# A change to a kernel

A Trainium2 kernel in raw Bass. Each change is traced through the code before it is run; then its result is given, and at the end why.

## The inputs

From the reference program:

~~~python
kernel_name = 'mk_xattn_ffn_d1_seqx_r4_2b2fab'
~~~

The reference program's inputs, by name, type and shape:

~~~text
x: float32 [16, 128, 256]
ctx_1024: float32 [16, 128, 256]
mask_Bx1x1xS2_ik0: int32 [16, 1, 1, 128]
mask_1x1xSxS2_ik0: int32 [1, 1, 128, 128]
L0_xattn_Wq: float32 [256, 256]
L0_xattn_bq: float32 [256]
L0_xattn_Wk: float32 [256, 256]
L0_xattn_bk: float32 [256]
L0_xattn_Wv: float32 [256, 256]
L0_xattn_bv: float32 [256]
L0_ffn_Ws1: float32 [256, 1024]
L0_ffn_bs1: float32 [1024]
L0_ffn_Ws2: float32 [512, 256]
L0_ffn_bs2: float32 [256]
L0_ffn_We1: float32 [12, 256, 1536]
L0_ffn_be1: float32 [12, 1536]
L0_ffn_We2: float32 [12, 768, 256]
L0_ffn_be2: float32 [12, 256]
L0_ffn_Wr: float32 [256, 12]
L0_ffn_br: float32 [12]
~~~

## The kernel

This version passes the check below. Parts that the changes do not touch are left out, as marked.

~~~python
import concourse.bass as bass
from concourse import mybir
P = 128
B, S, D = 16, 128, 256
H, HD = 16, 16
N = B * S
PAIRS = B // 2
E = 12
HR, HS = 3 * D, 2 * D
KC = D // P
TAU = 1.5
EPS = 1e-5
FILL = -1e30
TILES = N // P
SLOTS = (2 * N + (P - 1) * E + (E - 2)) // P
RING = 3
W1R, W2R = KC * 2 * HR, (HR // P) * D
W1S, W2S = KC * 2 * HS, (HS // P) * D
SLOT_W = 2 * (W1R + W2R)
VW = 2 * HD
ROWS = E + 2
SHARED_ROW, V_ROW = E, E + 1
C_ID, C_UP = 0, P
C_LOQ = 2 * P
C_LOB = C_LOQ + 1
C_ROW = C_LOB + 1
C_RANK = C_ROW + 1
C_SLOT = C_RANK + E
C_STEP = C_SLOT + SLOTS
C_ALL = C_STEP + E - 1
def build(nc, x_d, ctx_d, pad_d, sub_d, wq_d, wk_d, wv_d, bq_d, bk_d, bias_d, tab_d, ws1_d, ws2_d, w1_d,
# ... lines 32 to 34 left out
    ALU, ACT, AX = mybir.AluOpType, mybir.ActivationFunctionType, mybir.AxisListType
    vec, act, pool, pe_ = nc.vector, nc.scalar, nc.gpsimd, nc.tensor
    xn2_dram = nc.dram_tensor("xn2_dram", (N, D), f32, kind="Internal").ap()
    rows_in = nc.dram_tensor("rows_in", (SLOTS * P, D), f32, kind="Internal").ap()
    rows_out = nc.dram_tensor("rows_out", (SLOTS * P, D), f32, kind="Internal").ap()
    at = [((nc.sbuf_base + 63) // 64) * 64]
    def size(shape, dt):
        n = 1
        for k in shape[1:]:
            n *= k
        return n * (2 if dt == bf16 else 4)
    offset_of = {}
    def put(name, shape, dt, where=at):
        t = nc.alloc_sbuf_tensor_at(name, shape, dt, offset=where[0])
        offset_of[name] = where[0]
        where[0] += (size(shape, dt) + 31) // 32 * 32
        return t
# ... lines 52 to 88 left out
    ring_at = at[0] - RING * SLOT_W * 4
# ... lines 90 to 103 left out
    low = [ring_at]
    wqh = put("wqh", [P, KC, 512], f32r, low)
    wql = put("wql", [P, KC, 512], f32r, low)
    wkh = put("wkh", [P, KC, 512], f32r, low)
    wkl = put("wkl", [P, KC, 512], f32r, low)
    wvh = put("wvh", [P, KC, D], f32r, low)
    wvl = put("wvl", [P, KC, D], f32r, low)
    aTh = [put(f"aTh{i}", [P, KC, 256], f32r, low) for i in range(2)]
    aTl = [put(f"aTl{i}", [P, KC, 256], f32r, low) for i in range(2)]
    q_st = [put(f"q_st{i}", [P, 4, 256], f32r, low) for i in range(2)]
    k_hi = [put(f"k_hi{i}", [P, 4, 256], f32r, low) for i in range(2)]
    k_lo = [put(f"k_lo{i}", [P, 4, 256], f32r, low) for i in range(2)]
    v_sb = [put(f"v_sb{i}", [P, 2, H, VW], f32, low) for i in range(2)]
    prob = [put(f"prob{i}", [P, 2, 4, P], f32, low) for i in range(2)]
    probT = put("probT", [P, 2, 4, P], f32, low)
    assert low[0] <= ring_at + 2 * SLOT_W * 4, low[0] - ring_at - 2 * SLOT_W * 4
    wk1 = [work_at[0]]
    xn1 = put("xn1", [P, 2, D], f32, wk1)
    q_cut = put("q_cut", [P, 4, 256], f32r, wk1)
    bqs = put("bqs", [P, 4], f32, wk1)
    bqc = put("bqc", [P, 4], f32, wk1)
# ... lines 125 to 137 left out
    wq_raw = put("wq_raw", [P, KC, 512], f32, pro)
    wk_raw = put("wk_raw", [P, KC, 512], f32, pro)
    wv_raw = put("wv_raw", [P, KC, D], f32, pro)
# ... lines 141 to 172 left out
    ps_s = nc.alloc_psum_tensor("ps_s", [P, 4, 512], f32)
    ps_t = nc.alloc_psum_tensor("ps_t", [P, 2, 512], f32)
    ps_o = nc.alloc_psum_tensor("ps_o", [P, 512], f32)
    ps_x = nc.alloc_psum_tensor("ps_x", [P, 512], f32)
    step_bank = [ps_x[:, :], ps_t[:, 1, :]]
    def sem(name):
        return nc.alloc_semaphore(name)
    const_in, x_in, x_rest_in, ctx_in, wq_in, wk_in, wv_in = map(sem, (
        "const_in", "x_in", "x_rest_in", "ctx_in", "wq_in", "wk_in", "wv_in"))
    bias_in, mask_in, misc_in, zero_out, shared_in = map(sem, (
        "bias_in", "mask_in", "misc_in", "zero_out", "shared_in"))
    consts_ready, masks_ready, w_hi, w_ready, bias_cut_done, bias_ready = map(sem, (
        "consts_ready", "masks_ready", "w_hi", "w_ready", "bias_cut_done", "bias_ready"))
    scores_ready, shifted, maxed, exp_done, pt_ready, pt_copied, pv_done, normed = map(sem, (
        "scores_ready", "shifted", "maxed", "exp_done", "pt_ready", "pt_copied", "pv_done", "normed"))
# ... lines 188 to 192 left out
    xb_ready, xb_hi, xb_free, ln1_var, ln1_rs, ln2_var, ln2_rs, xn1_ready, xn2_ready, xn2_saved = map(sem, (
        "xb_ready", "xb_hi", "xb_free", "ln1_var", "ln1_rs", "ln2_var", "ln2_rs", "xn1_ready",
        "xn2_ready", "xn2_saved"))
# ... lines 196 to 210 left out
    ht_lo = [sem("ht_lo0"), sem("ht_lo1")]
    y_ready, y_done, shared_bias_in, sel_down_ready = map(sem, (
        "y_ready", "y_done", "shared_bias_in", "sel_down_ready"))
    raw1_in, raw2_in, conv_hi, converted = map(sem, ("raw1_in", "raw2_in", "conv_hi", "converted"))
    gathered = [sem(f"gathered{t}") for t in range(TILES)]
    combined, stored = sem("combined"), sem("stored")
    PLAN = [["cT", "xT", "k0"], ["v", "k1"], ["r", "q0"], ["q1", "l"]]
    PROJ = [s for unit in PLAN for s in unit if s not in "rl"]
    HI = [s for s in PROJ if s != "v"]
    def steps(n, first, last):
        return [s for s in PLAN[n] if (s not in "rl" or not first) and (s in "rl" or not last)]
    def before(p, n, k, first, last):
        base = len(PROJ) if first else 9 * p + 5
        return base + sum(len(steps(m, first, last)) for m in range(n)) + k
    def index_of(s, p, first, last):
        n = [s in unit for unit in PLAN].index(True)
        return before(p, n, steps(n, first, last).index(s), first, last)
    def each_pair(eng, body):
        body(0, 0, True, False)
        with eng.Fori(0, (PAIRS - 4) // 2) as i:
            body(i * 2 + 1, 1, False, False)
            body(i * 2 + 2, 0, False, False)
        body(PAIRS - 3, 1, False, False)
        body(PAIRS - 2, 0, False, False)
        body(PAIRS - 1, 1, False, True)
    UNITS = 4 * PAIRS
    BACK = 5
    FRONT = TILES - BACK
    B0 = FRONT + SLOTS
    BACK_PLACE = E % RING
    ROUTED_IN = 2
    RANKS_AT = 256
    PAIR_STEPS_END = 9 * (PAIRS - 1) + 5 + 2
    block = nc.Block()
    with block:
        @block.sync
        def _(sp):
            sp.dma_start(x_all[:, 0:2 * D].rearrange("p (t d) -> p t d", d=D),
                         x_d[0:2 * P, :].rearrange("(t p) d -> p t d", p=P)).then_inc(x_in, 16)
            sp.dma_start(cbuf[:, :, :], ctx_d[0:2 * P, :].rearrange("(t p) d -> p t d", p=P)).then_inc(ctx_in, 16)
            sp.dma_start(wk_raw[:, :, :], wk_d.rearrange("(c p) n -> p c n", p=P)).then_inc(wk_in, 16)
            sp.dma_start(wv_raw[:, :, :], wv_d.rearrange("(c p) n -> p c n", p=P)).then_inc(wv_in, 16)
            sp.dma_start(wq_raw[:, :, :], wq_d.rearrange("(c p) n -> p c n", p=P)).then_inc(wq_in, 16)
            sp.dma_start(sub_b[:, :], sub_d).then_inc(mask_in, 16)
            sp.dma_start(pad_b[:, :], pad_d.partition_broadcast(P)).then_inc(mask_in, 16)
            sp.dma_start(x_all[:, 2 * D:].rearrange("p (t d) -> p t d", d=D),
                         x_d[2 * P:, :].rearrange("(t p) d -> p t d", p=P)).then_inc(x_rest_in, 16)
            sp.dma_start(wr[:, :, :], wr_d.rearrange("(c p) n -> p c n", p=P)).then_inc(router_in, 16)
            sp.dma_start(br[:, :], br_d.partition_broadcast(P)).then_inc(router_in, 16)
            def load_ctx(pp):
                sp.dma_start(cbuf[:, :, :], ctx_d[bass.ds(pp * 2 * P, 2 * P), :]
                             .rearrange("(t p) d -> p t d", p=P)).then_inc(ctx_in, 16)
            sp.wait_ge(xb_ready, PROJ.index("cT") + 1)
            load_ctx(1)
            sp.wait_ge(w_ready, 3)
            sp.dma_start(stage1[:, 0:W1S].rearrange("p (c n) -> p c n", c=KC),
                         ws1_d.rearrange("(c p) n -> p c n", p=P)).then_inc(shared_in, 16)
# ... lines 268 to 274 left out
            def save_xn2(q):
                sp.wait_ge(xn2_ready, q + 1)
                sp.dma_start(xn2_all[:, bass.ds(q * 2 * D, 2 * D)], xn2p[:, :, :].rearrange("p t d -> p (t d)")).then_inc(xn2_saved, 16)
                sp.dma_start(xn2_dram[bass.ds(q * 2 * P, 2 * P), :].rearrange("(t p) d -> p t d", p=P),
                             xn2p[:, :, :]).then_inc(xn2_saved, 16)
            def load_row(src, t, s, par):
                if not (isinstance(t, int) and t < 2):
                    sp.wait_ge(xt_ready, t - 1)
                sp.dma_start(xrow[:, par, :], src[bass.ds(s * P, P), :]).then_inc(xrow_in[par], 16)
            def pair(p, par, first, last):
                if not last:
                    sp.wait_ge(xb_ready, index_of("cT", p, first, last) + 1)
                    load_ctx(p + 2)
                if not first:
                    save_xn2(p - 1)
# ... lines 290 to 307 left out
            def store_y(s, par):
                sp.wait_ge(y_done, FRONT + s + 1)
                sp.dma_start(rows_out[bass.ds(s * P, P), :], y_row[:, par, :]).then_inc(y_out[par], 16)
            def load_slot(s, par):
                load_row(rows_in, s + FRONT, s, (par + FRONT) % 2)
# ... lines 313 to 329 left out
        def _(pe):
            def transposes(dst, src, n):
                for c in range(KC):
                    for b in range(n):
                        last = pe_.transpose(dst[:, (c * n + b) * P:(c * n + b + 1) * P],
                                             src[:, b, c * P:(c + 1) * P], ident)
                return last
            def step(s, pp, par, idx, bank):
                if not (isinstance(idx, int) and idx < 2):
                    pe.wait_ge(xb_free, idx - 1)
                ps = step_bank[bank]
                if s == "xT":
                    pe.wait_ge(xn1_ready, pp + 1)
                    last = transposes(ps, xn1, 2)
                elif s == "cT":
                    pe.wait_ge(ctx_in, 16 * (pp + 1))
                    last = transposes(ps, cbuf, 2)
                elif s[0] in "qk":
                    wh, wl, a = (wqh, wql, 0) if s[0] == "q" else (wkh, wkl, 1)
                    for gg in range(2):
                        cols = slice((2 * int(s[1]) + gg) * P, (2 * int(s[1]) + gg + 1) * P)
                        n = 0
                        for w, t in ((wh, aTh), (wh, aTl), (wl, aTh)):
                            for c in range(KC):
                                last = pe_.matmul(ps[:, gg * 256:(gg + 1) * 256], w[:, c, cols], t[a][:, c, :],
                                                  start=n == 0, stop=n == 5)
                                n += 1
                else:
                    for b in range(2):
                        n = 0
                        for t, w in ((aTh, wvh), (aTh, wvl), (aTl, wvh)):
                            for c in range(KC):
                                pe_.matmul(ps[:, b * D:(b + 1) * D], t[1][:, c, b * P:(b + 1) * P], w[:, c, :],
                                           start=n == 0, stop=False)
                                n += 1
                        last = pe_.matmul(ps[:, b * D:(b + 1) * D], sel_v[:, :], bias_tab[:, :],
                                          start=False, stop=True)
                last.then_inc(xb_ready, 1)
            def router(s, q, idx, bank):
                pe.wait_ge(xb_free, idx - (0 if isinstance(idx, int) and idx == PAIR_STEPS_END + 1 else 1))
                ps = step_bank[bank]
                if s == "r":
                    pe.wait_ge(xn2_ready, q + 1)
                    last = transposes(ps, xn2p, 2)
                else:
                    for b in range(2):
                        for c in range(KC):
                            last = pe_.matmul(ps[:, b * E:(b + 1) * E], xn2T[:, c, b * P:(b + 1) * P], wr[:, c, :],
                                              start=c == 0, stop=c == KC - 1)
                last.then_inc(xb_ready, 1)
            def scores(p, par, n):
                b, u = n // 2, n % 2
                U = p * 4 + n
                if not (isinstance(p, int) and p == 0 and n < 2):
                    pe.wait_ge(shifted, U - 1)
                for jj in range(2):
                    j = 2 * u + jj
                    pe_.matmul(ps_s[:, j, :].rearrange("p (g t) -> p g t", g=4), ident_b[:, :],
                               mask_b[:, bass.ds(p * 2 + b, 1), :].broadcast_to([P, 4, P]), start=True, stop=False)
                for g in range(4):
                    for k in (k_hi, k_lo):
                        for j in (2 * u, 2 * u + 1):
                            last = pe_.matmul(ps_s[:, j, g * P:(g + 1) * P],
                                              q_st[par][32 * j:32 * j + 32, g, b * P:(b + 1) * P],
                                              k[par][32 * j:32 * j + 32, g, b * P:(b + 1) * P],
                                              start=False, stop=g == 3 and k is k_lo)
                last.then_inc(scores_ready, 1)
            def prob_transposes(U, n, jj):
                pe.wait_ge(exp_done, U + 1)
                if not (isinstance(U, int) and U == 0 and jj == 0):
                    pe.wait_ge(pt_copied, 2 * U + jj)
                for g in range(4):
                    last = pe_.transpose(ps_t[:, 0, g * P:(g + 1) * P], prob[n % 2][:, jj, g, :], ident)
                last.then_inc(pt_ready, 1)
            def values(U, n, par, batch):
                b, u = n // 2, n % 2
                pe.wait_ge(pt_copied, 2 * U + 2)
                if u == 0 and not (isinstance(batch, int) and batch == 0):
                    pe.wait_ge(normed, batch)
                for g in range(4):
                    for jj in range(2):
                        h = 4 * g + 2 * u + jj
                        j = 2 * u + jj
                        last = pe_.matmul(ps_o[32 * j:32 * j + VW, g * P:(g + 1) * P], v_sb[par][:, b, h, :],
                                          probT[:, jj, g, :], start=True, stop=True)
                        if g == 3:
                            last.then_inc(pv_done, 1)
            def out_transposes(batch):
                pe.wait_ge(ot_copied, batch + 1)
                for g in range(4):
                    last = pe_.transpose(ps_o[:, g * P:(g + 1) * P], outT[:, g * P:(g + 1) * P], ident)
                last.then_inc(ot_ready, 1)
            pe.wait_ge(const_in, 16)
            for k, s in enumerate(PROJ):
                if s == "xT":
                    pe.wait_ge(idents_ready, 1)
                if s == "k0":
                    pe.wait_ge(w_ready, 1)
                if s == "v":
                    pe.wait_ge(w_ready, 2)
                    pe.wait_ge(bias_ready, 1)
                if s == "q0":
                    pe.wait_ge(w_ready, 3)
                step(s, 0, 0, k, k % 2)
            pe.wait_ge(masks_ready, 1)
            pe.wait_ge(v_ones, 2)
            pe.wait_ge(router_in, 32)
            def pair(p, par, first, last):
                for n in range(4):
                    if n == 0:
                        pe.wait_ge(xb_free, before(p, 0, 0, first, last))
                    scores(p, par, n)
                    rest = list(enumerate(steps(n, first, last)))
                    prev = not (first and n == 0)
                    pn, ppar, pbatch = (n - 1) % 4, par if n else 1 - par, p * 2 + (n - 1) // 2
                    def next_step():
                        if rest:
                            k, st = rest.pop(0)
                            idx, bank = before(p, n, k, first, last), before(par, n, k, first, last) % 2
                            if st in ("r", "l"):
                                router(st, p - 1, idx, bank)
                            else:
                                step(st, p + 1, 1 - par, idx, bank)
                    if prev:
                        prob_transposes(p * 4 + n - 1, pn, 0)
                    next_step()
                    if prev:
                        prob_transposes(p * 4 + n - 1, pn, 1)
                    next_step()
                    if prev:
                        values(p * 4 + n - 1, pn, ppar, pbatch)
                    next_step()
                    if n % 2 == 0 and prev:
                        out_transposes(pbatch)
            each_pair(pe, pair)
            def up(t, s, u, routed, place):
                half_w = (HR if routed else HS) // 2
                w1 = W1R if routed else W1S
                full = 2 * (HR if routed else HS)
                if u == 0:
                    pe.wait_ge(xt_lo, t + 1)
                if not (isinstance(t, int) and t == 0):
                    pe.wait_ge(hid_done[u], t)
                for part in range(2):
                    out = ps_s[:, 2 * u + part, 0:half_w]
                    lo_col = part * (full // 2) + u * half_w
                    n = 0
                    for x, off in ((xTh, 0), (xTh, w1), (xTl, 0)):
                        for c in range(KC):
                            a = off + c * full + lo_col
                            last = pe_.matmul(out, x[:, c, :], weights(place, a, half_w), start=n == 0, stop=n == 5)
                            n += 1
                last.then_inc(up_ready[u], 1)
            def weights(place, a, width):
                return ring[:, bass.ds(place, 1), a:a + width].rearrange("p o n -> p (o n)")
            def hid_transposes(t, u, routed):
                nch = (HR if routed else HS) // 2 // P
                pe.wait_ge(hid_done[u], t + 1)
                if not (isinstance(t, int) and t == 0):
                    pe.wait_ge(ht_lo[u], t)
                for c in range(nch):
                    last = pe_.transpose(ps_t[:, u, c * P:(c + 1) * P], ag[u][:, 0, c * P:(c + 1) * P], ident)
                last.then_inc(ht_ready[u], 1)
            def x_transposes(t, par, turn):
                pe.wait_ge(xrow_in[par], (turn + 1) * 16)
                if not (isinstance(t, int) and t == 0):
                    pe.wait_ge(xt_lo, t)
                for c in range(KC):
                    last = pe_.transpose(ps_x[:, c * P:(c + 1) * P], xrow[:, par, c * P:(c + 1) * P], ident)
                last.then_inc(xt_ready, 1)
# ... lines 500 to 519 left out
            def ranks():
# ... lines 521 to 532 left out
                last.then_inc(ranks_ready, 1)
            def tile(t, s, routed, place, prev, prev_routed=None, last=False, par=None, turn=None):
                if prev is not None:
                    hid_transposes(t - 1, 0, prev_routed)
# ... lines 537 to 546 left out
            def ring_place(s):
                return pe.value_load(tab_ring[0:1, bass.ds(s, 1)], min_val=0, max_val=RING - 1)
            def expert_ready(s):
                need = pe.value_load(tab_need[0:1, bass.ds(s, 1)], min_val=2, max_val=E + 1)
                pe.wait_ge(converted, need)
            SH = RING - 1
            TURN_S, TURN = 4, 6
            assert PAIR_STEPS_END % 2 == 0
            prob_transposes(UNITS - 1, 3, 0)
            pe.wait_ge(xb_free, PAIR_STEPS_END - 1)
            x_transposes(0, 0, 0)
            prob_transposes(UNITS - 1, 3, 1)
            values(UNITS - 1, 3, 1, B - 1)
            pe.wait_ge(converted, 1)
            pe.wait_ge(shifted, UNITS)
            up(0, 0, 0, False, SH)
            out_transposes(B - 1)
            up(0, 0, 1, False, SH)
            router("r", PAIRS - 1, PAIR_STEPS_END, 0)
            router("l", PAIRS - 1, PAIR_STEPS_END + 1, 1)
            x_transposes(1, 1, 0)
            pe.wait_ge(xb_free, PAIR_STEPS_END + 2)
            for s in range(1, ROUTED_IN + 1):
                tile(s, s, False, SH, SH, False)
# ... lines 571 to 603 left out
        def _(sc):
            sc.dma_start(const[:, :], const_d).then_inc(const_in, 16)
            sc.dma_start(bias_raw[:, :], tab_d).then_inc(bias_in, 16)
            sc.dma_start(bks[:, :], bk_d).then_inc(misc_in, 16)
            sc.dma_start(bqs[:, :], bq_d).then_inc(misc_in, 16)
            sc.wait_ge(const_in, 16)
            act.activation(ident_b[:, :], ident, ACT.Identity)
            act.activation(upper_b[:, :], const[:, C_UP:C_UP + P], ACT.Identity).then_inc(idents_ready, 1)
            def weights_hi(hi, raw, loaded):
                sc.wait_ge(loaded, 16)
                act.activation(hi[:, :, :], raw[:, :, :], ACT.Identity).then_inc(w_hi, 1)
            def step(s, pp, par, idx, bank):
                ps = step_bank[bank]
                sc.wait_ge(xb_ready, idx + 1)
                if s in ("xT", "cT"):
                    act.activation(aTh[s == "cT"][:, :, :], ps[:, :].rearrange("p (c n) -> p c n", c=KC),
                                   ACT.Identity).then_inc(xb_hi, 1)
                elif s[0] in "qk":
                    for gg in range(2):
                        g = 2 * int(s[1]) + gg
                        src = ps[:, gg * 256:(gg + 1) * 256]
                        if s[0] == "q":
                            last = act.activation(q_cut[:, g, :], src, ACT.Identity, bias=bqc[:, g:g + 1],
                                                  scale=const[:, C_LOQ:C_LOQ + 1])
                        else:
                            last = act.activation(k_hi[par][:, g, :], src, ACT.Identity, bias=bks[:, g:g + 1])
                    last.then_inc(xb_hi, 1)
                else:
                    sc.wait_ge(xb_free, idx)
                    act.activation(v_sb[par][:, :, :, 0:HD],
                                   ps[:, :].rearrange("p (b h d) -> p b h d", b=2, h=H), ACT.Identity)\
                        .then_inc(xb_free, 1)
            def prob_copy(U, jj):
                sc.wait_ge(pt_ready, 2 * U + jj + 1)
                if not (isinstance(U, int) and U == 0):
                    sc.wait_ge(pv_done, 2 * U + jj - 1)
                act.activation(probT[:, jj, :, :], ps_t[:, 0, :].rearrange("p (g t) -> p g t", g=4),
                               ACT.Identity).then_inc(pt_copied, 1)
            def out_copy(batch):
                sc.wait_ge(pv_done, batch * 4 + 4)
                act.activation(outT[:, :], ps_o[:, :], ACT.Identity).then_inc(ot_copied, 1)
            def exp(U, n):
                sc.wait_ge(shifted, U + 1)
                act.activation(prob[n % 2][:, :, :, :], prob[n % 2][:, :, :, :], ACT.Exp, scale=1.0 / HD ** 0.5)\
                    .then_inc(exp_done, 1)
            def router(s, idx, bank):
                if s == "r":
                    ps = step_bank[bank]
                    sc.wait_ge(xb_ready, idx + 1)
                    sc.wait_ge(xb_free, idx)
                    act.activation(xn2T[:, :, :], ps[:, :].rearrange("p (c n) -> p c n", c=KC), ACT.Identity)\
                        .then_inc(xb_free, 1)
            for k, s in enumerate(PROJ):
                if k == 1:
                    weights_hi(wkh, wk_raw, wk_in)
                if s == "v":
                    weights_hi(wvh, wv_raw, wv_in)
                    weights_hi(wqh, wq_raw, wq_in)
                if s == "k0":
                    sc.wait_ge(misc_in, 32)
                if s == "q0":
                    sc.wait_ge(consts_ready, 1)
                step(s, 0, 0, k, k % 2)
            def pair(p, par, first, last):
                for n in range(4):
                    U = p * 4 + n - 1
                    rest = list(enumerate(steps(n, first, last)))
                    prev = not (first and n == 0)
                    def next_step():
                        if rest:
                            k, st = rest.pop(0)
                            idx, bank = before(p, n, k, first, last), before(par, n, k, first, last) % 2
                            if st in "rl":
                                router(st, idx, bank)
                            else:
                                step(st, p + 1, 1 - par, idx, bank)
                    if prev:
                        prob_copy(U, 0)
                    next_step()
                    if prev:
                        prob_copy(U, 1)
                    if n == 0:
                        next_step()
                    if n % 2 == 0 and prev:
                        out_copy(p * 2 + (n - 1) // 2)
                    exp(p * 4 + n, n)
                    next_step()
                    next_step()
            each_pair(sc, pair)
            def gelu(t, u, routed):
                half_w = (HR if routed else HS) // 2
                sc.wait_ge(up_copied[u], t + 1)
                act.activation(ps_s[:, 2 * u + 1, 0:half_w], ag[u][:, 1, 0:half_w], ACT.Gelu).then_inc(gelu_done[u], 1)
            def hid_hi(t, u, routed):
                nch = (HR if routed else HS) // 2 // P
                sc.wait_ge(ht_ready[u], t + 1)
                if not (isinstance(t, int) and t == 0):
                    sc.wait_ge(y_ready, t)
                act.activation(hTh[u][:, 0:nch, :], ps_t[:, u, 0:nch * P].rearrange("p (c n) -> p c n", c=nch),
                               ACT.Identity).then_inc(ht_hi[u], 1)
            def x_hi(t):
                sc.wait_ge(xt_ready, t + 1)
                if not (isinstance(t, int) and t == 0):
                    sc.wait_ge(up_ready[1], t)
                act.activation(xTh[:, :, :], ps_x[:, 0:D].rearrange("p (c n) -> p c n", c=KC), ACT.Identity)\
                    .then_inc(xt_hi, 1)
            def pick_down(s):
                if not (isinstance(s, int) and s == 0):
                    sc.wait_ge(y_ready, s + FRONT)
                act.activation(sel_down[:, :], sel_ind[:, bass.ds(s, 1)].broadcast_to([P, P]), ACT.Identity)\
                    .then_inc(sel_down_ready, 1)
            def tile(t, s, routed, prev_routed=None, last=False):
                if prev_routed is not None:
                    hid_hi(t - 1, 0, prev_routed)
                    hid_hi(t - 1, 1, prev_routed)
                    if prev_routed:
                        pick_down(s - 1)
                gelu(t, 0, routed)
                if not last:
                    x_hi(t + 1)
                gelu(t, 1, routed)
            prob_copy(UNITS - 1, 0)
            x_hi(0)
            prob_copy(UNITS - 1, 1)
            out_copy(B - 1)
            gelu(0, 0, False)
            router("r", PAIR_STEPS_END, 0)
            gelu(0, 1, False)
            x_hi(1)
            with sc.Fori(1, FRONT) as s:
                tile(s, s, False, False)
            sc.wait_ge(gap_ready, 1)
            act.activation(ex[:, :], ex[:, :], ACT.Exp).then_inc(ex_ready, 1)
            tile(FRONT, 0, True, False)
            sc.wait_ge(tables_ready, 1)
            with sc.Fori(1, SLOTS) as s:
                tile(s + FRONT, s, True, True)
# ... lines 741 to 746 left out
        def _(ve):
            own_steps = [0]
            def chain(ins):
                own_steps[0] += 1
                ins.then_inc(vstep, 1)
                ve.wait_ge(vstep, own_steps[0])
            def ln1_stats(pp):
                for b in range(2):
                    vec.bn_stats(bn1[:, b, :], x_all[:, bass.ds((pp * 2 + b) * D, D)]).then_inc(ln1_bn, 1)
                ve.wait_ge(ln1_bn, pp * 2 + 2)
                vec.memset(tick[:, :], 0.0)
                for b in range(2):
                    last = vec.bn_aggr(mv1[:, b, :], bn1[:, b, :])
                last.then_inc(ln1_var, 1)
            def ln1_apply(pp):
                ve.wait_ge(ln1_rs, pp + 1)
                for b in range(2):
                    last = vec.tensor_scalar(xn1[:, b, :], x_all[:, bass.ds((pp * 2 + b) * D, D)], mv1[:, b, 0:1],
                                             rs1[:, b:b + 1], ALU.subtract, ALU.mult)
                last.then_inc(xn1_ready, 1)
# ... lines 767 to 783 left out
            def weights_lo(lo, raw, hi, n):
                ve.wait_ge(w_hi, n + 1)
                vec.tensor_tensor(lo[:, :, :], raw[:, :, :], hi[:, :, :].bitcast(f32), ALU.subtract).then_inc(w_ready, 1)
            def step(s, pp, par, idx, hi_idx, bank):
                ps = step_bank[bank]
                if s in HI:
                    ve.wait_ge(xb_hi, hi_idx + 1)
                if s in ("xT", "cT"):
                    a = int(s == "cT")
                    vec.tensor_tensor(aTl[a][:, :, :], ps[:, :].rearrange("p (c n) -> p c n", c=KC),
                                      aTh[a][:, :, :].bitcast(f32), ALU.subtract).then_inc(xb_free, 1)
                elif s[0] in "qk":
                    for gg in range(2):
                        g = 2 * int(s[1]) + gg
                        src = ps[:, gg * 256:(gg + 1) * 256]
                        if s[0] == "q":
                            last = vec.scalar_tensor_tensor(q_st[par][:, g, :], src, bqs[:, g:g + 1],
                                                            q_cut[:, g, :].bitcast(f32), ALU.add, ALU.subtract)
                        else:
                            last = vec.scalar_tensor_tensor(k_lo[par][:, g, :], src, bks[:, g:g + 1],
                                                            k_hi[par][:, g, :].bitcast(f32), ALU.add, ALU.subtract)
                    last.then_inc(xb_free, 1)
            def router(s, q, idx, bank):
                ps = step_bank[bank]
                if s == "l":
                    ve.wait_ge(xb_ready, idx + 1)
                    vec.tensor_tensor(logits[:, bass.ds(q * 2, 2), :], ps[:, 0:2 * E].rearrange("p (t e) -> p t e", e=E),
                                      br[:, :].rearrange("p (o e) -> p o e", o=1).broadcast_to([P, 2, E]), ALU.add)\
                        .then_inc(xb_free, 1)
            for k, s in enumerate(PROJ):
                if s == "xT":
                    weights_lo(wkl, wk_raw, wkh, 0)
                if s == "k0":
                    ve.wait_ge(misc_in, 32)
                if s == "v":
                    weights_lo(wvl, wv_raw, wvh, 1)
                    weights_lo(wql, wq_raw, wqh, 2)
                    vec.tensor_scalar(bqc[:, :], bqs[:, :], const[:, C_LOQ:C_LOQ + 1], None, ALU.mult)\
                        .then_inc(consts_ready, 1)
                step(s, 0, 0, k, HI.index(s) if s in HI else 0, k % 2)
                if s == "v":
                    ve.wait_ge(mask_in, 32)
                    ve.wait_ge(router_in, 32)
# ... lines 827 to 842 left out
            def softmax_shift(U, n, between=None):
                u = n % 2
                ve.wait_ge(scores_ready, U + 1)
                src = ps_s[:, 2 * u:2 * u + 2, :].rearrange("p j (g t) -> p j g t", g=4)
                if not (isinstance(U, int) and U == 0):
                    ve.wait_ge(shifted, U)
                vec.tensor_reduce(nmax[:, :, :], src, AX.X, ALU.max, negate=True).then_inc(maxed, 1)
                if between:
                    between()
                ve.wait_ge(maxed, U + 1)
                if not (isinstance(U, int) and U < 2):
                    ve.wait_ge(pt_ready, 2 * (U - 1))
                vec.tensor_tensor(prob[n % 2][:, :, :, :], src,
                                  nmax[:, :, :].rearrange("p j (g o) -> p j g o", o=1).broadcast_to([P, 2, 4, P]), ALU.add)\
                    .then_inc(shifted, 1)
            def norm(p, b):
                ve.wait_ge(ot_ready, p * 2 + b + 1)
                o = ps_o[:, :].rearrange("p (h d) -> p h d", d=VW)
                vec.reciprocal(rden[:, :], o[:, :, HD]).then_inc(nstep, 1)
                ve.wait_ge(nstep, (p * 2 + b) * 2 + 1)
                vec.tensor_tensor(att[:, :].rearrange("p (h d) -> p h d", d=HD), o[:, :, 0:HD],
                                  rden[:, :].rearrange("p (h o) -> p h o", o=1).broadcast_to([P, H, HD]), ALU.mult)\
                    .then_inc(normed, 1)
            def residual(p, b):
                ve.wait_ge(normed, p * 2 + b + 1)
                xs = x_all[:, bass.ds((p * 2 + b) * D, D)]
                vec.tensor_tensor(xs, xs, att[:, :], ALU.add).then_inc(added, 1)
                ve.wait_ge(added, p * 2 + b + 1)
                vec.memset(tick[:, :], 0.0)
                vec.bn_stats(bn2[:, b, :], xs).then_inc(nstep, 1)
                if b == 1:
                    ve.wait_ge(nstep, (p * 2 + b) * 2 + 2)
                    vec.memset(tick[:, :], 0.0)
                    for i in range(2):
                        last = vec.bn_aggr(mv2[:, i, :], bn2[:, i, :])
                    last.then_inc(ln2_var, 1)
            def ln2_apply(q):
                ve.wait_ge(ln2_rs, q + 1)
                if not (isinstance(q, int) and q == 0):
                    ve.wait_ge(xn2_saved, q * 32)
                for b in range(2):
                    last = vec.tensor_scalar(xn2p[:, b, :], x_all[:, bass.ds((q * 2 + b) * D, D)], mv2[:, b, 0:1],
                                             rs2[:, b:b + 1], ALU.subtract, ALU.mult)
                last.then_inc(xn2_ready, 1)
            def pair(p, par, first, last):
                for n in range(4):
                    todo = list(enumerate(steps(n, first, last)))
                    def next_step():
                        k, st = todo.pop(0)
                        idx = before(p, n, k, first, last)
                        bank = before(par, n, k, first, last) % 2
                        if st in ("r", "l"):
                            router(st, p - 1, idx, bank)
                        else:
                            step(st, p + 1, 1 - par, idx, (p + 1) * len(HI) + (HI.index(st) if st in HI else 0), bank)
                    softmax_shift(p * 4 + n, n, next_step if n == 0 and todo else None)
                    if n == 3:
                        residual(p, 0)
                    if n == 1 and not first:
                        residual(p - 1, 1)
                    further = not last and not (isinstance(p, int) and p + 2 >= PAIRS)
                    if n == 1 and not first:
                        ln2_apply(p - 1)
                    if n == 2 and further:
                        ln1_stats(p + 2)
                    if n == 2:
                        norm(p, 0)
                    while todo:
                        next_step()
                    if n == 0 and not first:
                        norm(p - 1, 1)
                    if n == 3 and further:
                        ve.wait_ge(xb_ready, index_of("xT", p, first, last) + 1)
                        ln1_apply(p + 2)
            each_pair(ve, pair)
            three, wide = [P, TILES, E], [P, SLOTS, E - 1]
            def over_experts(a):
                return a.rearrange("p (t o) -> p t o", o=1).broadcast_to(three)
            def over_tiles(a):
                return a.rearrange("p (o e) -> p o e", o=1).broadcast_to(wide)
# ... lines 923 to 970 left out
            def choice_weights():
                ve.wait_ge(ex_ready, 1)
                chain(vec.tensor_scalar(top[:, 0, :], ex[:, :], 1.0, None, ALU.add))
                chain(vec.reciprocal(w_top[:, 0, :], top[:, 0, :]))
                chain(vec.tensor_tensor(w_top[:, 1, :], w_top[:, 0, :], ex[:, :], ALU.mult))
            def add_bias(t, u, routed, place):
                half_w = (HR if routed else HS) // 2
                cols = slice(u * half_w, (u + 1) * half_w)
                if routed:
                    bias = up_bias[:, bass.ds(place, 1), :, cols].rearrange("p o a n -> p (o a) n")
                elif place is not None:
                    bias = up_bias[:, place, :, cols]
                else:
                    bias = up_bias_s[:, :, cols]
                ve.wait_ge(up_ready[u], t + 1)
                if not (isinstance(t, int) and t == 0):
                    ve.wait_ge(ht_ready[u], t)
                vec.tensor_tensor(ag[u][:, :, 0:half_w], ps_s[:, 2 * u:2 * u + 2, 0:half_w], bias, ALU.add)\
                    .then_inc(up_copied[u], 1)
            def gate(t, u, routed):
                half_w = (HR if routed else HS) // 2
                ve.wait_ge(gelu_done[u], t + 1)
                vec.tensor_tensor(ag[u][:, 0, 0:half_w], ag[u][:, 0, 0:half_w], ps_s[:, 2 * u + 1, 0:half_w], ALU.mult)\
                    .then_inc(hid_done[u], 1)
            def hid_lo(t, u, routed):
                nch = (HR if routed else HS) // 2 // P
                ve.wait_ge(ht_hi[u], t + 1)
                vec.tensor_tensor(hTl[u][:, 0:nch, :], ps_t[:, u, 0:nch * P].rearrange("p (c n) -> p c n", c=nch),
                                  hTh[u][:, 0:nch, :].bitcast(f32), ALU.subtract).then_inc(ht_lo[u], 1)
            def x_lo(t):
                ve.wait_ge(xt_hi, t + 1)
                vec.tensor_tensor(xTl[:, :, :], ps_x[:, 0:D].rearrange("p (c n) -> p c n", c=KC),
                                  xTh[:, :, :].bitcast(f32), ALU.subtract).then_inc(xt_lo, 1)
            def y_copy(t, s, routed, par, turn):
                ve.wait_ge(y_ready, t + 1)
                if routed:
                    if not (isinstance(turn, int) and turn == 0):
                        ve.wait_ge(y_out[par], 16 * turn)
                    vec.tensor_copy(y_row[:, par, :], ps_o[:, 0:D]).then_inc(y_done, 1)
                else:
                    a = x_all[:, bass.ds(s * D, D)]
                    vec.tensor_tensor(a, ps_o[:, 0:D], a, ALU.add).then_inc(y_done, 1)
# ... lines 1013 to 1021 left out
                if not last:
                    x_lo(t + 1)
                add_bias(t, 1, routed, place)
                gate(t, 1, routed)
                if prev_routed is not None:
                    y_copy(t - 1, s - 1 if prev_s is None else prev_s, prev_routed, par, turn)
            x_lo(0)
            ve.wait_ge(shared_bias_in, 16)
            add_bias(0, 0, False, None)
            norm(PAIRS - 1, 1)
            residual(PAIRS - 1, 1)
            add_bias(0, 1, False, None)
            ln2_apply(PAIRS - 1)
# ... lines 1035 to 1037 left out
            x_lo(1)
            ve.wait_ge(xb_free, PAIR_STEPS_END + 2)
            choose(0, pick1)
            tile(1, 1, False, False)
# ... lines 1042 to 1060 left out
            def combine(t):
                ve.wait_ge(gathered[t], 32)
                if t >= FRONT:
                    ve.wait_ge(y_done, B0 + t - FRONT + 1)
                a = x_all[:, t * D:(t + 1) * D]
                for k in range(2):
                    vec.scalar_tensor_tensor(a, gath[:, t, k, :], w_top[:, k, t:t + 1], a, ALU.mult, ALU.add)\
                        .then_inc(combined, 1)
                    ve.wait_ge(combined, 2 * t + k + 1)
# ... lines 1070 to 1081 left out
        def _(gp):
            def rstd(var_sem, out_sem, mv, ve_t, rs_t, q, step_sem):
                gp.wait_ge(var_sem, q + 1)
                pool.tensor_tensor(ve_t[:, :], mv[:, :, 1], eps[:, :], ALU.add).then_inc(step_sem, 1)
                gp.wait_ge(step_sem, q + 1)
                pool.tensor_tensor(rs_t[:, :], ve_t[:, :], half[:, :], ALU.pow).then_inc(out_sem, 1)
# ... lines 1088 to 1101 left out
            SH, PIECE = RING - 1, 512
# ... lines 1103 to 1105 left out
            def load_raw1(e):
                gp.dma_start(stage1[:, :].rearrange("p (c n) -> p c n", c=KC),
                             w1_d[e, :, :].rearrange("(c p) n -> p c n", p=P)).then_inc(raw1_in, 16)
            def load_raw2(e):
                gp.dma_start(stage2[:, :].rearrange("p (c n) -> p c n", n=D),
                             w2_d[e, :, :].rearrange("(c p) n -> p c n", p=P)).then_inc(raw2_in, 16)
# ... lines 1112 to 1114 left out
            def pair(p, par, first, last):
                if not first:
                    rstd(ln2_var, ln2_rs, mv2, ve2, rs2, p - 1, pstep2)
                if not last and not (isinstance(p, int) and p + 2 >= PAIRS):
                    rstd(ln1_var, ln1_rs, mv1, ve1, rs1, p + 2, pstep)
            each_pair(gp, pair)
            rstd(ln2_var, ln2_rs, mv2, ve2, rs2, PAIRS - 1, pstep2)
            def load_up_bias(e):
                gp.dma_start(up_bias[:, e % RING, :, :].rearrange("p a n -> p (a n)"),
                             bias_d[e, 0:2 * HR].partition_broadcast(P))\
                    .then_inc(up_bias_in if e else first_bias_in, 16)
# ... lines 1126 to 1192 left out
def kernel(**inputs):
# ... lines 1194 to 1197 left out
    def arr(name):
        return np.ascontiguousarray(inputs[name])
    def heads(w):
        v = w.reshape(w.shape[:-1] + (4, 4, 1, HD))
        return np.ascontiguousarray(np.broadcast_to(v, w.shape[:-1] + (4, 4, 2, HD)))
# ... lines 1203 to 1233 left out
    args = [nc.dram_tensor(f"in_{n}", a.shape, mybir.dt.from_np(a.dtype), kind="ExternalInput").ap()
            for n, a in arrays.items()]
    out = nc.dram_tensor("out_0", (N, D), mybir.dt.float32, kind="ExternalOutput").ap()
# ... lines 1237 to 1240 left out
~~~

## The check

Each version is built for the chip and then run in the instruction-level simulator with its race detector on. The run must end, and the outputs must be finite and agree with the reference within bounds. A version can fail by a data race, a semaphore race, a deadlock, NaN or inf, wrong values, a read of memory that it has not written, or a refusal by the build. The simulator fills memory that was never written with NaN and refuses most reads of bytes that still belong to an earlier tile.

## Change 1, to the kernel above

~~~diff
--- before.py
+++ after.py
@@ -115,7 +115,10 @@
     k_lo = [put(f"k_lo{i}", [P, 4, 256], f32r, low) for i in range(2)]
     v_sb = [put(f"v_sb{i}", [P, 2, H, VW], f32, low) for i in range(2)]
     prob = [put(f"prob{i}", [P, 2, 4, P], f32, low) for i in range(2)]
-    probT = put("probT", [P, 2, 4, P], f32, low)
+    probT = [put("probT0", [P, 2, 4, P], f32, low)]
+    spare = [ring_at + 2 * SLOT_W * 4 + 2 * (W1S + W2S) * 4]
+    probT.append(put("probT1", [P, 2, 4, P], f32, spare))
+    assert spare[0] <= ring_at + 3 * SLOT_W * 4
     assert low[0] <= ring_at + 2 * SLOT_W * 4, low[0] - ring_at - 2 * SLOT_W * 4
     wk1 = [work_at[0]]
     xn1 = put("xn1", [P, 2, D], f32, wk1)
@@ -214,7 +217,7 @@
     raw1_in, raw2_in, conv_hi, converted = map(sem, ("raw1_in", "raw2_in", "conv_hi", "converted"))
     gathered = [sem(f"gathered{t}") for t in range(TILES)]
     combined, stored = sem("combined"), sem("stored")
-    PLAN = [["cT", "xT", "k0"], ["v", "k1"], ["r", "q0"], ["q1", "l"]]
+    PLAN = [["cT", "xT", "k0"], ["k1", "q0"], ["v"], ["r", "q1", "l"]]
     PROJ = [s for unit in PLAN for s in unit if s not in "rl"]
     HI = [s for s in PROJ if s != "v"]
     def steps(n, first, last):
@@ -249,8 +252,8 @@
                          x_d[0:2 * P, :].rearrange("(t p) d -> p t d", p=P)).then_inc(x_in, 16)
             sp.dma_start(cbuf[:, :, :], ctx_d[0:2 * P, :].rearrange("(t p) d -> p t d", p=P)).then_inc(ctx_in, 16)
             sp.dma_start(wk_raw[:, :, :], wk_d.rearrange("(c p) n -> p c n", p=P)).then_inc(wk_in, 16)
+            sp.dma_start(wq_raw[:, :, :], wq_d.rearrange("(c p) n -> p c n", p=P)).then_inc(wq_in, 16)
             sp.dma_start(wv_raw[:, :, :], wv_d.rearrange("(c p) n -> p c n", p=P)).then_inc(wv_in, 16)
-            sp.dma_start(wq_raw[:, :, :], wq_d.rearrange("(c p) n -> p c n", p=P)).then_inc(wq_in, 16)
             sp.dma_start(sub_b[:, :], sub_d).then_inc(mask_in, 16)
             sp.dma_start(pad_b[:, :], pad_d.partition_broadcast(P)).then_inc(mask_in, 16)
             sp.dma_start(x_all[:, 2 * D:].rearrange("p (t d) -> p t d", d=D),
@@ -411,7 +414,7 @@
                         h = 4 * g + 2 * u + jj
                         j = 2 * u + jj
                         last = pe_.matmul(ps_o[32 * j:32 * j + VW, g * P:(g + 1) * P], v_sb[par][:, b, h, :],
-                                          probT[:, jj, g, :], start=True, stop=True)
+                                          probT[n % 2][:, jj, g, :], start=True, stop=True)
                         if g == 3:
                             last.then_inc(pv_done, 1)
             def out_transposes(batch):
@@ -425,11 +428,11 @@
                     pe.wait_ge(idents_ready, 1)
                 if s == "k0":
                     pe.wait_ge(w_ready, 1)
+                if s == "q0":
+                    pe.wait_ge(w_ready, 2)
                 if s == "v":
-                    pe.wait_ge(w_ready, 2)
+                    pe.wait_ge(w_ready, 3)
                     pe.wait_ge(bias_ready, 1)
-                if s == "q0":
-                    pe.wait_ge(w_ready, 3)
                 step(s, 0, 0, k, k % 2)
             pe.wait_ge(masks_ready, 1)
             pe.wait_ge(v_ones, 2)
@@ -441,7 +444,8 @@
                     scores(p, par, n)
                     rest = list(enumerate(steps(n, first, last)))
                     prev = not (first and n == 0)
-                    pn, ppar, pbatch = (n - 1) % 4, par if n else 1 - par, p * 2 + (n - 1) // 2
+                    behind = not (first and n < 2)
+                    pn, ppar, pbatch = (n - 2) % 4, par if n >= 2 else 1 - par, p * 2 + (n - 2) // 2
                     def next_step():
                         if rest:
                             k, st = rest.pop(0)
@@ -451,15 +455,15 @@
                             else:
                                 step(st, p + 1, 1 - par, idx, bank)
                     if prev:
-                        prob_transposes(p * 4 + n - 1, pn, 0)
+                        prob_transposes(p * 4 + n - 1, (n - 1) % 4, 0)
                     next_step()
+                    if behind:
+                        values(p * 4 + n - 2, pn, ppar, pbatch)
                     if prev:
-                        prob_transposes(p * 4 + n - 1, pn, 1)
+                        prob_transposes(p * 4 + n - 1, (n - 1) % 4, 1)
                     next_step()
-                    if prev:
-                        values(p * 4 + n - 1, pn, ppar, pbatch)
                     next_step()
-                    if n % 2 == 0 and prev:
+                    if n % 2 == 1 and behind:
                         out_transposes(pbatch)
             each_pair(pe, pair)
             def up(t, s, u, routed, place):
@@ -555,13 +559,14 @@
             prob_transposes(UNITS - 1, 3, 0)
             pe.wait_ge(xb_free, PAIR_STEPS_END - 1)
             x_transposes(0, 0, 0)
+            values(UNITS - 2, 2, 1, B - 1)
             prob_transposes(UNITS - 1, 3, 1)
-            values(UNITS - 1, 3, 1, B - 1)
             pe.wait_ge(converted, 1)
             pe.wait_ge(shifted, UNITS)
             up(0, 0, 0, False, SH)
+            values(UNITS - 1, 3, 1, B - 1)
+            up(0, 0, 1, False, SH)
             out_transposes(B - 1)
-            up(0, 0, 1, False, SH)
             router("r", PAIRS - 1, PAIR_STEPS_END, 0)
             router("l", PAIRS - 1, PAIR_STEPS_END + 1, 1)
             x_transposes(1, 1, 0)
@@ -630,14 +635,16 @@
                     last.then_inc(xb_hi, 1)
                 else:
                     sc.wait_ge(xb_free, idx)
+                    if not (isinstance(pp, int) and pp < 2):
+                        sc.wait_ge(pv_done, pp * 8 - 8)
                     act.activation(v_sb[par][:, :, :, 0:HD],
                                    ps[:, :].rearrange("p (b h d) -> p b h d", b=2, h=H), ACT.Identity)\
                         .then_inc(xb_free, 1)
-            def prob_copy(U, jj):
+            def prob_copy(U, n, jj):
                 sc.wait_ge(pt_ready, 2 * U + jj + 1)
-                if not (isinstance(U, int) and U == 0):
-                    sc.wait_ge(pv_done, 2 * U + jj - 1)
-                act.activation(probT[:, jj, :, :], ps_t[:, 0, :].rearrange("p (g t) -> p g t", g=4),
+                if not (isinstance(U, int) and U < 2):
+                    sc.wait_ge(pv_done, 2 * U - 2)
+                act.activation(probT[n % 2][:, jj, :, :], ps_t[:, 0, :].rearrange("p (g t) -> p g t", g=4),
                                ACT.Identity).then_inc(pt_copied, 1)
             def out_copy(batch):
                 sc.wait_ge(pv_done, batch * 4 + 4)
@@ -656,9 +663,10 @@
             for k, s in enumerate(PROJ):
                 if k == 1:
                     weights_hi(wkh, wk_raw, wk_in)
+                if s == "q0":
+                    weights_hi(wqh, wq_raw, wq_in)
                 if s == "v":
                     weights_hi(wvh, wv_raw, wv_in)
-                    weights_hi(wqh, wq_raw, wq_in)
                 if s == "k0":
                     sc.wait_ge(misc_in, 32)
                 if s == "q0":
@@ -678,15 +686,13 @@
                             else:
                                 step(st, p + 1, 1 - par, idx, bank)
                     if prev:
-                        prob_copy(U, 0)
+                        prob_copy(U, (n - 1) % 4, 0)
                     next_step()
+                    exp(p * 4 + n, n)
+                    if n % 2 == 1 and not (first and n < 2):
+                        out_copy(p * 2 + (n - 2) // 2)
                     if prev:
-                        prob_copy(U, 1)
-                    if n == 0:
-                        next_step()
-                    if n % 2 == 0 and prev:
-                        out_copy(p * 2 + (n - 1) // 2)
-                    exp(p * 4 + n, n)
+                        prob_copy(U, (n - 1) % 4, 1)
                     next_step()
                     next_step()
             each_pair(sc, pair)
@@ -722,9 +728,9 @@
                 if not last:
                     x_hi(t + 1)
                 gelu(t, 1, routed)
-            prob_copy(UNITS - 1, 0)
+            prob_copy(UNITS - 1, 3, 0)
             x_hi(0)
-            prob_copy(UNITS - 1, 1)
+            prob_copy(UNITS - 1, 3, 1)
             out_copy(B - 1)
             gelu(0, 0, False)
             router("r", PAIR_STEPS_END, 0)
@@ -816,8 +822,9 @@
                 if s == "k0":
                     ve.wait_ge(misc_in, 32)
                 if s == "v":
-                    weights_lo(wvl, wv_raw, wvh, 1)
-                    weights_lo(wql, wq_raw, wqh, 2)
+                    weights_lo(wvl, wv_raw, wvh, 2)
+                if s == "q0":
+                    weights_lo(wql, wq_raw, wqh, 1)
                     vec.tensor_scalar(bqc[:, :], bqs[:, :], const[:, C_LOQ:C_LOQ + 1], None, ALU.mult)\
                         .then_inc(consts_ready, 1)
                 step(s, 0, 0, k, HI.index(s) if s in HI else 0, k % 2)
@@ -896,20 +903,20 @@
                         else:
                             step(st, p + 1, 1 - par, idx, (p + 1) * len(HI) + (HI.index(st) if st in HI else 0), bank)
                     softmax_shift(p * 4 + n, n, next_step if n == 0 and todo else None)
-                    if n == 3:
-                        residual(p, 0)
-                    if n == 1 and not first:
+                    further = not last and not (isinstance(p, int) and p + 2 >= PAIRS)
+                    if n == 0 and not first:
+                        residual(p - 1, 0)
+                    if n == 2 and not first:
                         residual(p - 1, 1)
-                    further = not last and not (isinstance(p, int) and p + 2 >= PAIRS)
-                    if n == 1 and not first:
-                        ln2_apply(p - 1)
                     if n == 2 and further:
                         ln1_stats(p + 2)
-                    if n == 2:
-                        norm(p, 0)
                     while todo:
                         next_step()
-                    if n == 0 and not first:
+                    if n == 2 and not first:
+                        ln2_apply(p - 1)
+                    if n == 3:
+                        norm(p, 0)
+                    if n == 1 and not first:
                         norm(p - 1, 1)
                     if n == 3 and further:
                         ve.wait_ge(xb_ready, index_of("xT", p, first, last) + 1)
@@ -1025,6 +1032,7 @@
                 gate(t, 1, routed)
                 if prev_routed is not None:
                     y_copy(t - 1, s - 1 if prev_s is None else prev_s, prev_routed, par, turn)
+            residual(PAIRS - 1, 0)
             x_lo(0)
             ve.wait_ge(shared_bias_in, 16)
             add_bias(0, 0, False, None)
~~~

### Trace

1. Diff inventory, in order.
- `probT` becomes two buffers; `probT1` goes in the ring's third slot, behind the shared weights.
- `PLAN` becomes `cT,xT,k0 | k1,q0 | v | r,q1,l`, which changes `PROJ` and indices on `xb_ready` and `xb_free`.
- SP: `wq_raw` is loaded before `wv_raw`.
- PE `values`: reads `probT[n % 2]`.
- PE prologue: `w_ready` is 2 for q0 and 3 for v.
- PE `pair`: `values` trails by two units and `out_transposes` moves to odd n.
- PE tail: `values(UNITS - 2)` is added and the order of `up` and `out_transposes` changes.
- ACT: v gains a `pv_done` wait; `prob_copy` waits `2 * U - 2`; `exp` and `out_copy` move; wqh is cut before wvh.
- DVE: `weights_lo` numbers swap, `norm`/`residual`/`ln2_apply` move, and `residual(PAIRS - 1, 0)` joins the tail.

2. Space. W1R = 2·2·768 = 3072, W2R = 6·256 = 1536, SLOT_W = 9216 words = 36864 bytes. The shared weights take 2·(2048+1024)·4 = 24576 bytes of slot 2. `probT1` needs 2·4·128·4 = 4096, and 12288 are left. The new assert holds. Whether `pro` staging or later writers of slot 2 touch those bytes is decided on left-out lines.

3. Index counts. PROJ has 7 entries and HI 6. Pair 0 runs idx 7..13, and pair 1 starts at 9+5 = 14. Each middle pair has 9 steps. Pair 7 starts at 68 with two steps, and `PAIR_STEPS_END` = 70. The numbering is contiguous, and `HI.index` matches ACT's order.

4. Prologue weights. ACT cuts wkh, wqh, wvh, so `w_hi` is 1, 2, 3. DVE calls `weights_lo` with n = 0, 1, 2 for wkl, wql, wvl in loop order (q0 precedes v). PE waits 1, 2, 3. These agree. The producer of `bias_ready` is left out.

5. `probT` reuse. `prob_copy(U, ., jj)` overwrites the buffer of unit U-2, whose last reader is `values(U-2)`. The wait `pv_done >= 2U-2` equals 2·(U-1) increments, which is units 0..U-2. For U=2 it is 2, unit 0 finished; for U=31 it is 60, unit 29 finished. PE issues `values(U-2)` at the trip before `prob_transposes(U,0)`, so no cycle forms.

6. `v_sb` reuse. At pair p, v for pp = p+1 overwrites the buffer of pair p-1. `pv_done >= 8p` covers units up to 4p-1, and `values(4p-1)` runs on PE at n=1, before v at n=2. For p=0, pp=1 has no wait and no earlier reader.

7. `ps_o` and the norm chain. At n=0 `values(4p-2)` opens nothing until batch 2p-1 is normed behind: it waits `normed >= 2p-1`, supplied by `norm(p-1,0)` at DVE n=3. At n=1 `out_transposes(2p-1)` follows `values(4p-1)`; ACT's `out_copy` waits `pv_done >= 8p`. `norm(p-1,1)` follows at n=1, then `values(4p)` at n=2 waits `normed >= 2p`. No cycle. `nstep` alternates norm, residual: batch m waits 2m+1 after 2m earlier increments. The tail's `residual(PAIRS-1,0)` keeps this before `norm(PAIRS-1,1)`.

8. Does l find `xn2T` finished in a middle pair? r is idx i, q1 is i+1, l is i+2. PE's `router("l")` waits `xb_free >= i+1`, which counts steps 0..i, r included. ACT's r waits `xb_free >= i` before incrementing, and q1's DVE increment needs `xb_hi` from ACT work issued after r. Closed by the distance of two.

9. The same question in the last pair. `steps(3, False, True)` drops q1 and keeps `["r", "l"]`; units 0..2 are empty. So r is idx 68 and l is idx 69, adjacent in one unit. PE executes
`pe.wait_ge(xb_free, idx - (0 if ... idx == PAIR_STEPS_END + 1 else 1))`.
The exception is 71, so l at 69 waits only for 68. That value is already reached by steps 0..67 and says nothing of r.

10. Is there another wait that orders l behind ACT's r? PE at p=7, n=3, U=30: `prob_transposes(30, 2, 0)`; r transposes; `values(29, ...)`, waiting `pt_copied >= 60`; `prob_transposes(30, 2, 1)`, waiting `exp_done >= 31` and `pt_copied >= 61`; then l. ACT at n=3: `prob_copy(30, 2, 0)` makes `pt_copied` 61, then r's activation writes `xn2T`, then `exp(31)`, `out_copy`, and `prob_copy(30, 2, 1)` for 62. So 61 comes from the instruction just before r, and `exp_done` 31 came at n=2. `values(29)` has u=1 and takes no `normed` wait. Nothing on PE depends on the r activation.

11. In the old order r sat in unit 2 and l in unit 3. PE's first `prob_transposes` of unit 3 waited `pt_copied >= 60`, supplied by the ACT copy issued after r. That cover came from the placement and disappears when both share a unit.

12. Consequence: PE's l matmuls read `xn2T[:, c, ...]` while ACT's activation `xn2T <- ps` has no ordering ahead of them. The Trainium skill's overview states that engines run in parallel and synchronize only through semaphores, so this is an unordered write and read of the same SBUF bytes. The buffer holds pair 5's transpose, so the read would be finite but stale if early.

13. A second effect: DVE's l waits `xb_ready >= 70` and increments `xb_free`, unordered with ACT's r increment. PE's `pe.wait_ge(xb_free, PAIR_STEPS_END - 1)`, value 69, stands before `x_transposes(0, 0, 0)` on `ps_x`. r uses bank `before(1,3,0)` = 14 % 2 = 0, which is `ps_x`.

14. Remaining places: `ln2_apply(p-1)` at DVE n=2 precedes r at n=3, and PE waits `xn2_ready >= p`. `out_transposes(B-1)` in the tail follows `values(31)`, and `out_copy` waits `pv_done` 64. Both hold.

15. Weighing: the first certain missing order is the `xn2T` read by the last in-loop l against ACT's r write, at pair 7, unit 3. No earlier deadlock or build refusal shows in the printed lines. The forecast is a data race.

Verdict before the run: it fails with a data race (chance of passing: 5 in 100).

### Result

The version failed with a data race.

~~~text
RaceCondition: Single-core race (core 0)
READ(xn2T_132) without proper synchronization with prior op WRITE(xn2T_132) which is Activation instruction #210, but this READ is only synchronized with Activation instructions through #209.
Prior Instruction I-5294 : ACT Activation wait:S[xb_free]>=68 out=[dt.float32@xn2T_132_set:[[512, 128], [1, 512]]] in=[dt.float32@ps_x_set:[[512, 128], [1, 512]], 0, 1, 0] func=ActivationFunctionType.Identity  update:S[xb_free]++1
Current Instruction I-2120 :  PE Matmult wait:S[xb_free]>=68 out=[dt.float32@ps_t_set+512:[[1024, 128], [1, 12]]] in=[dt.float32@wr_59_set:[[24, 128], [1, 12]], dt.float32@xn2T_132_set:[[512, 128], [1, 128]]] start_tensor_calc=True stop_tensor_calc=False tile_size=(128, 128) tile_position=(0, 0) 
~~~

## Trying a fix

Step 9, with steps 10 to 12, found this fault. The matmul I-2120 is the last pair's l, idx 69, waiting `xb_free` >= 68; the unsynchronized write I-5294, Activation #210, is its r, idx 68, whose own wait is also 68. Including r in l's count requires 69.

~~~diff
--- before.py
+++ after.py
@@ -370,5 +370,5 @@
                 last.then_inc(xb_ready, 1)
             def router(s, q, idx, bank):
-                pe.wait_ge(xb_free, idx - (0 if isinstance(idx, int) and idx == PAIR_STEPS_END + 1 else 1))
+                pe.wait_ge(xb_free, idx - (0 if isinstance(idx, int) and idx in (PAIR_STEPS_END - 1, PAIR_STEPS_END + 1) else 1))
                 ps = step_bank[bank]
                 if s == "r":
~~~

At idx 69 the wait becomes 69, which needs r's increment; DVE's l increment comes only after the matmul, so the count is unambiguous, also for the tail's wait of 69. ACT issues r before anything that needs l, so no cycle forms. The remaining risk is a hidden fault: `probT1` in the ring's third slot, or left-out loads that relied on `values(UNITS - 1)` preceding `up(0, 0, 0)`. Chance of passing: 66 in 100.

The patched version passed the check.

The run confirms that a wait of 69 orders the last in-loop l behind r's write; the patched version was not run on a chip. The patch cures the fault with one necessary order, gives up only the unordered overlap of that write and the l matmuls, and keeps the whole change. The forecast's risks over `probT1` and loads rest on left-out lines; the simulator did not report them.

## Why change 1 failed

The rule comes from `router`: a wait of `idx - 1` leaves out the increment of the step just before. It is enough only when another step lies between r and l, or when another wait orders them. In the first kernel r sat in unit 2 and l in unit 3 of the last pair, and PE's first `prob_transposes` of unit 3 also waited for `exp_done` 31, raised by ACT after r. A chip is exposed too: the Trainium skill's architecture overview says that engines run in parallel and synchronize only through semaphores, so l can read the old transpose (not run).

The trace in hindsight. The forecast before the first run was right, and steps 9 and 10 decided it. One clause of step 7 is false: `values(4p-2)` itself writes batch 2p-1, so it does not wait for batch 2p-1 to be normed. Its wait `normed >= 2p-1` asks for batches 0..2p-2, the last of them from `norm(p-1, 0)`, as the rest of that sentence has it; the conclusion that no cycle forms stands. Step 2 left the use of the third ring slot, and step 4 the producer of `bias_ready`, to left-out lines. The simulator pass of the patched version raises no objection there, but settles nothing about the chip.

To carry over. When a change regroups a step plan whose entries are dropped in the first or last pair, recompute each consumer's wait in those edge pairs: a wait of `idx - 1` covers the producer only while another step lies between them or another wait orders them.
